# A change to a kernel

A Trainium2 kernel in Tile for eight cores. Each change is traced through the code before it is run; then its result is given, and at the end why.

## The inputs

From the reference program:

~~~python
kernel_name = 'mk_xattn_ffn_d1_seqx_r8_e2d1ea'
~~~

The reference program's inputs, by name, type and shape, before any split over the cores:

~~~text
x: bfloat16 [4, 256, 128]
ctx_768: bfloat16 [4, 1601, 96]
L0_xattn_Wq: bfloat16 [128, 512]
L0_xattn_Wk: bfloat16 [96, 512]
L0_xattn_Wv: bfloat16 [96, 512]
L0_xattn_Wo: bfloat16 [512, 128]
L0_xattn_bo: bfloat16 [128]
L0_ffn_router_w: bfloat16 [128, 8]
L0_ffn_router_b: bfloat16 [8]
L0_ffn_sw1: bfloat16 [128, 256]
L0_ffn_sb1: bfloat16 [256]
L0_ffn_sw2: bfloat16 [256, 128]
L0_ffn_sb2: bfloat16 [128]
L0_ffn_rw1: bfloat16 [8, 128, 256]
L0_ffn_rb1: bfloat16 [8, 256]
L0_ffn_rw2: bfloat16 [8, 256, 128]
L0_ffn_rb2: bfloat16 [8, 128]
~~~

## The kernel

This version passes the check below. Lines that stand in the diff are not repeated here, as marked.

~~~python
from concourse import mybir
import concourse.bass as bass
ACT = mybir.ActivationFunctionType
# ... lines 4 to 9 stand in the diff
    return {"x": (b, "hbm", None), "ctx_768": (b, None, None)}
def kernel(tc, ins, outs):
    nc = tc.nc
    out = outs[0][:, :, :]
# ... lines 14 to 247 stand in the diff
~~~

## The check

Each version is built for the chip and then run in the instruction-level simulator with its race detector on. The run must end, and the outputs must be finite and agree with the reference within bounds. A version can fail by a data race, a semaphore race, a deadlock, NaN or inf, wrong values, a read of memory that it has not written, or a refusal by the build. The simulator fills memory that was never written with NaN and refuses most reads of bytes that still belong to an earlier tile. Tile gives a tile its slot at its first write; tiles of one tag take their slots in the order in which the code first writes them, while other ready work may be reordered; a deadlock over slots is found when the kernel is built. The race detector takes semaphore waits and drains, with what follows from them, as order. Queue order serves between TensorE's matmuls and transposes, except in the row-tile case below; on another engine it does not order a compute instruction's write after an earlier compute instruction's read, whatever the distance. It also counts as data races, when nothing orders them, two engines on one PSUM bank and 32-partition quadrant, reads included; two matmuls from different row tiles of one tiling mode into one bank and quadrant; and two Pool instructions in which different Q7 cores both read or both write the same 16 partitions, the cores being counted from each operand's start partition. A wait on an engine's compute instruction covers its earlier compute instructions. Most reads of SBUF or PSUM bytes last written under another tensor's name are refused, padding included.

## Change 1, to the kernel above

~~~diff
--- before.py
+++ after.py
@@ -4,6 +4,7 @@
 ALU = mybir.AluOpType
 BF = mybir.dt.bfloat16
 F32 = mybir.dt.float32
+U32 = mybir.dt.uint32
 AX = mybir.AxisListType
 def input_shard_spec():
     b = ("core_a", "core_b")
@@ -14,234 +15,373 @@
     ins = {k: v[tuple(slice(None) for _ in v.shape)] for k, v in ins.items()}
     x_d = ins["x"][0]
     c_d = ins["ctx_768"][0]
-    NT = 13
     KL = 65
     with (
         tc.sbuf_pool(name="w", bufs=1) as wp,
         tc.sbuf_pool(name="es", bufs=3) as ep,
         tc.psum_pool(name="big", bufs=2) as big,
-        tc.psum_pool(name="op", bufs=1) as op,
-        tc.psum_pool(name="misc", bufs=2) as misc,
+        tc.psum_pool(name="opa", bufs=1) as opa,
+        tc.psum_pool(name="opb", bufs=1) as opb,
+        tc.psum_pool(name="yp", bufs=1) as yp,
+        tc.psum_pool(name="mp", bufs=1) as mp,
     ):
         mine = wp.tile([128, 128], BF, name="mine")
         every = wp.tile([128, 8, 128], BF, name="every")
-        with tc.collective(replica_groups=[list(range(8))], shared_outs=[every[:]], sems=1) as cc:
+        def sb(name, shape, dt=BF):
+            return wp.tile(shape, dt, name=name)
+        with tc.collective(replica_groups=[list(range(8))], shared_outs=[every[:]], sems=1) as cc, tc.manual_schedule():
             (recv,) = cc.sems
-            nc.scalar.preload_act_table_set("natural_log_exp_and_others")
-            x_sb = wp.tile([128, 128], BF, name="x_sb")
-            ctx = wp.tile([128, 12, 96], BF, name="ctx")
-            ctxl = wp.tile([KL, 96], BF, name="ctxl")
-            wq = wp.tile([128, 512], BF, name="wq")
-            wk = wp.tile([96, 512], BF, name="wk")
-            wv = wp.tile([96, 512], BF, name="wv")
-            wo = wp.tile([128, 4, 128], BF, name="wo")
-            bo = wp.tile([1, 128], BF, name="bo")
-            rw = wp.tile([128, 8], BF, name="rw")
-            rb = wp.tile([1, 8], BF, name="rb")
-            w1 = wp.tile([128, 9, 256], BF, name="w1")
-            w2 = wp.tile([128, 9, 256], BF, name="w2")
-            b1 = wp.tile([9, 256], BF, name="b1")
-            b2 = wp.tile([1, 9, 128], BF, name="b2")
-            nc.sync.dma_start(out=x_sb[:], in_=x_d)
-            nc.scalar.dma_start(out=ctx[:], in_=c_d[0:1536].rearrange("(p t) c -> p t c", t=12))
-            nc.sync.dma_start(out=wq[:], in_=ins["L0_xattn_Wq"])
-            nc.scalar.dma_start(out=wk[:], in_=ins["L0_xattn_Wk"])
-            nc.sync.dma_start(out=ctxl[:], in_=c_d[1536:1601])
-            nc.sync.dma_start(out=wv[:], in_=ins["L0_xattn_Wv"])
-            nc.sync.dma_start(out=wo[:], in_=ins["L0_xattn_Wo"].rearrange("(j p) d -> p j d", p=128))
-            nc.sync.dma_start(out=bo[:], in_=ins["L0_xattn_bo"].unsqueeze(0))
-            nc.sync.dma_start(out=w1[:, 0, :], in_=ins["L0_ffn_sw1"])
-            nc.sync.dma_start(out=w1[:, 1:9, :], in_=ins["L0_ffn_rw1"].rearrange("e d h -> d e h"))
-            nc.sync.dma_start(out=w2[:, 0, :], in_=ins["L0_ffn_sw2"].rearrange("(p k) d -> p (k d)", k=2))
-            nc.sync.dma_start(out=w2[:, 1:9, :], in_=ins["L0_ffn_rw2"].rearrange("e (p k) d -> p e (k d)", k=2))
-            nc.sync.dma_start(out=rw[:], in_=ins["L0_ffn_router_w"])
-            nc.sync.dma_start(out=rb[:], in_=ins["L0_ffn_router_b"].unsqueeze(0))
-            nc.sync.dma_start(out=b1[0:1, :], in_=ins["L0_ffn_sb1"].unsqueeze(0))
-            nc.sync.dma_start(out=b1[1:9, :], in_=ins["L0_ffn_rb1"])
-            nc.sync.dma_start(out=b2[:, 0, :], in_=ins["L0_ffn_sb2"].unsqueeze(0))
-            nc.sync.dma_start(out=b2[:, 1:9, :], in_=ins["L0_ffn_rb2"].unsqueeze(0))
-            ident = wp.tile([128, 128], BF, name="ident")
-            nc.gpsimd.memset(ident[:], 0.0)
-            nc.gpsimd.affine_select(out=ident[:], in_=ident[:], compare_op=ALU.not_equal, fill=1.0,
-                                    base=0, pattern=[[-1, 128]], channel_multiplier=1)
-            ident32 = wp.tile([128, 128], F32, name="ident32")
-            nc.gpsimd.tensor_copy(out=ident32[:], in_=ident[:])
-            rw32 = wp.tile([128, 8], F32, name="rw32")
-            nc.gpsimd.tensor_copy(out=rw32[:], in_=rw[:])
-            ones1 = wp.tile([1, 128], BF, name="ones1")
-            nc.gpsimd.memset(ones1[:], 1.0)
-            eps = wp.tile([128, 1], F32, name="eps")
-            nc.gpsimd.memset(eps[:], 1e-5)
-            ind = wp.tile([9, 9, 128], BF, name="ind")
-            nc.gpsimd.memset(ind[:], 0.0)
-            nc.gpsimd.affine_select(out=ind[:], in_=ind[:], compare_op=ALU.not_equal, fill=1.0,
-                                    base=0, pattern=[[-1, 9], [0, 128]], channel_multiplier=1)
-            ctx1 = wp.tile([128, 13, 97], BF, name="ctx1")
-            nc.gpsimd.memset(ctx1[:, :, 96:97], 1.0)
-            nc.gpsimd.tensor_copy(out=ctx1[:, 0:12, 0:96], in_=ctx[:])
-            nc.gpsimd.tensor_copy(out=ctx1[0:KL, 12, 0:96], in_=ctxl[:])
-            def layernorm(src, dst, tag):
-                st = wp.tile([128, 6], F32, name="st" + tag)
-                mv = wp.tile([128, 2], F32, name="mv" + tag)
-                rs = wp.tile([128, 2], F32, name="rs" + tag)
-                nc.vector.bn_stats(out=st[:], in_=src)
-                nc.vector.bn_aggr(out=mv[:], in_=st[:])
-                nc.scalar.activation(out=rs[:, 0:1], in_=mv[:, 1:2], func=ACT.Ln, bias=eps[:])
-                nc.scalar.activation(out=rs[:, 1:2], in_=rs[:, 0:1], func=ACT.Exp, scale=-0.5)
-                nc.vector.tensor_scalar(out=dst, in0=src, scalar1=mv[:, 0:1], scalar2=rs[:, 1:2],
-                                        op0=ALU.subtract, op1=ALU.mult)
-            xn = wp.tile([128, 128], BF, name="xn")
-            layernorm(x_sb[:], xn[:], "a")
-            wkT = wp.tile([128, 4, 96], BF, name="wkT")
-            ps = misc.tile([128, 4, 96], BF, tag="m")
+            V, A, T, P, S = nc.vector, nc.scalar, nc.tensor, nc.gpsimd, nc.sync
+            A.preload_act_table_set("natural_log_exp_and_others")
+            x_sb = sb("x_sb", [128, 128])
+            ctx = sb("ctx", [128, 12, 96])
+            ctxl = sb("ctxl", [KL, 96])
+            wq = sb("wq", [128, 512])
+            wk = sb("wk", [96, 512])
+            wv = sb("wv", [96, 512])
+            wo = sb("wo", [128, 4, 128])
+            bo = sb("bo", [1, 128])
+            bob = sb("bob", [128, 128])
+            rw = sb("rw", [128, 8])
+            rb = sb("rb", [1, 8])
+            w1 = sb("w1", [128, 9, 256])
+            w2 = sb("w2", [128, 9, 256])
+            b1 = sb("b1", [9, 256])
+            b2 = sb("b2", [1, 9, 128])
+            cv = c_d[0:1536].rearrange("(p t) c -> p t c", t=12)
+            S.dma_start(out=x_sb[:], in_=x_d)
+            S.dma_start(out=wk[:], in_=ins["L0_xattn_Wk"])
+            S.dma_start(out=wq[:], in_=ins["L0_xattn_Wq"])
+            S.dma_start(out=ctx[:, 0:4, :], in_=cv[:, 0:4, :])
+            S.dma_start(out=ctx[:, 4:12, :], in_=cv[:, 4:12, :])
+            S.dma_start(out=ctxl[:], in_=c_d[1536:1601])
+            S.dma_start(out=wv[:], in_=ins["L0_xattn_Wv"])
+            S.dma_start(out=wo[:], in_=ins["L0_xattn_Wo"].rearrange("(j p) d -> p j d", p=128))
+            S.dma_start(out=bo[:], in_=ins["L0_xattn_bo"].unsqueeze(0))
+            S.dma_start(out=bob[:], in_=ins["L0_xattn_bo"].unsqueeze(0).to_broadcast([128, 128]))
+            S.dma_start(out=rw[:], in_=ins["L0_ffn_router_w"])
+            S.dma_start(out=rb[:], in_=ins["L0_ffn_router_b"].unsqueeze(0))
+            S.dma_start(out=b1[0:1, :], in_=ins["L0_ffn_sb1"].unsqueeze(0))
+            S.dma_start(out=b1[1:9, :], in_=ins["L0_ffn_rb1"])
+            S.dma_start(out=b2[:, 0, :], in_=ins["L0_ffn_sb2"].unsqueeze(0))
+            S.dma_start(out=b2[:, 1:9, :], in_=ins["L0_ffn_rb2"].unsqueeze(0))
+            S.dma_start(out=w1[:, 0, :], in_=ins["L0_ffn_sw1"])
+            S.dma_start(out=w1[:, 1:9, :], in_=ins["L0_ffn_rw1"].rearrange("e d h -> d e h"))
+            S.dma_start(out=w2[:, 0, :], in_=ins["L0_ffn_sw2"].rearrange("(p k) d -> p (k d)", k=2))
+            S.dma_start(out=w2[:, 1:9, :], in_=ins["L0_ffn_rw2"].rearrange("e (p k) d -> p e (k d)", k=2))
+            warm = sb("warm", [128, 512])
+            V.memset(warm[:], 0.0)
+            eps = sb("eps", [128, 1], F32)
+            V.memset(eps[:], 1e-5)
+            ones = sb("ones", [128, 128])
+            V.memset(ones[:], 1.0)
+            onesd = sb("onesd", [128, 128])
+            V.memset(onesd[:], 1.0 / 128)
+            ident = sb("ident", [128, 128])
+            P.memset(ident[:], 0.0)
+            P.affine_select(out=ident[:], in_=ident[:], compare_op=ALU.not_equal, fill=1.0,
+                            base=0, pattern=[[-1, 128]], channel_multiplier=1)
+            ones1 = ones[0:1, :]
+            ctx1 = sb("ctx1", [128, 13, 97])
+            P.memset(ctx1[:, :, 96:97], 1.0)
+            iota = sb("iota", [128, 8], F32)
+            P.iota(iota[:], pattern=[[1, 8]], base=0, channel_multiplier=0, allow_small_or_imprecise_dtypes=True)
+            P.tensor_copy(out=ctx1[:, 0:4, 0:96], in_=ctx[:, 0:4, :])
+            P.tensor_copy(out=ctx1[:, 4:12, 0:96], in_=ctx[:, 4:12, :])
+            P.tensor_copy(out=ctx1[0:KL, 12, 0:96], in_=ctxl[:])
+            ind = sb("ind", [9, 9, 128])
+            P.memset(ind[:], 0.0)
+            P.affine_select(out=ind[:], in_=ind[:], compare_op=ALU.not_equal, fill=1.0,
+                            base=0, pattern=[[-1, 9], [0, 128]], channel_multiplier=1)
+            rw32 = sb("rw32", [128, 8], F32)
+            rbh = sb("rbh", [1, 8])
+            P.tensor_scalar(out=rw32[:], in0=rw[:], scalar1=0.5, scalar2=None, op0=ALU.mult)
+            P.tensor_scalar(out=rbh[:], in0=rb[:], scalar1=0.5, scalar2=None, op0=ALU.mult)
+            xb = sb("xb", [128, 128], F32)
+            P.tensor_tensor(out=xb[:], in0=x_sb[:], in1=bob[:], op=ALU.add)
+            def dummy(tile, n, w=512):
+                for _ in range(n):
+                    T.matmul(tile[:, 0, 0:w], lhsT=warm[:, 0:128], rhs=warm[:, 0:w], start=True, stop=True)
+            st = sb("st", [128, 6], F32)
+            mv = sb("mv", [128, 2], F32)
+            rs = sb("rs", [128, 2], F32)
+            xn = sb("xn", [128, 128])
+            V.bn_stats(out=st[:], in_=x_sb[:])
+            V.bn_aggr(out=mv[:], in_=st[:])
+            A.activation(out=rs[:, 0:1], in_=mv[:, 1:2], func=ACT.Ln, bias=eps[:])
+            A.activation(out=rs[:, 1:2], in_=rs[:, 0:1], func=ACT.Exp, scale=-0.5)
+            V.tensor_scalar(out=xn[:], in0=x_sb[:], scalar1=mv[:, 0:1], scalar2=rs[:, 1:2],
+                            op0=ALU.subtract, op1=ALU.mult)
+            wm = big.tile([128, 2, 512], F32, tag="s", name="wm")
+            dummy(wm, 6)
+            wkT = sb("wkT", [128, 4, 96])
+            wk_ps = yp.tile([128, 4, 96], BF, tag="y", name="wk_ps")
             for j in range(4):
-                nc.tensor.transpose(ps[:, j, :], wk[:, j * 128:(j + 1) * 128], ident[0:96, 0:96])
-            nc.vector.tensor_copy(out=wkT[:], in_=ps[:])
-            xnT = wp.tile([128, 128], BF, name="xnT")
-            ps = misc.tile([128, 128], BF, tag="m")
-            nc.tensor.transpose(ps[:], xn[:], ident[:])
-            nc.vector.tensor_copy(out=xnT[:], in_=ps[:])
-            qT = wp.tile([128, 4, 128], BF, name="qT")
-            ps = misc.tile([128, 4, 128], F32, tag="m")
+                T.transpose(wk_ps[:, j, :], wk[:, j * 128:(j + 1) * 128], ident[0:96, 0:96])
+            A.copy(out=wkT[:], in_=wk_ps[:])
+            xnT = sb("xnT", [128, 128])
+            xn_ps = opa.tile([128, 128], BF, tag="o", name="xn_ps")
+            T.transpose(xn_ps[:], xn[:], ident[:])
+            V.tensor_copy(out=xnT[:], in_=xn_ps[:])
+            dummy(wm, 1, 256)
+            qT = sb("qT", [128, 4, 128])
+            q_ps = opb.tile([128, 4, 128], F32, tag="o", name="q_ps")
             for j in range(4):
-                nc.tensor.matmul(ps[:, j, :], lhsT=wq[:, j * 128:(j + 1) * 128], rhs=xnT[:], start=(j == 0), stop=(j == 3))
-            nc.vector.tensor_copy(out=qT[:], in_=ps[:])
-            ctxT = wp.tile([96, 13, 128], BF, name="ctxT")
-            for g, (a, b) in enumerate(((0, 4), (4, 8), (8, 13))):
-                ps = big.tile([96, 8, 128], BF, tag="s")
+                T.matmul(q_ps[:, j, :], lhsT=wq[:, j * 128:(j + 1) * 128], rhs=xnT[:], start=(j == 0), stop=(j == 3))
+            V.tensor_copy(out=qT[:, 0, :], in_=q_ps[:, 0, :])
+            A.copy(out=qT[:, 1, :], in_=q_ps[:, 1, :])
+            ctxT = sb("ctxT", [96, 13, 128])
+            c_ps = mp.tile([96, 8, 128], BF, tag="m", name="c_ps")
+            for t in range(4):
+                T.transpose(c_ps[:, t, :], ctx[:, t, :], ident[:])
+            V.tensor_copy(out=ctxT[:, 0, :], in_=c_ps[:, 0, :])
+            A.copy(out=ctxT[:, 1:3, :], in_=c_ps[:, 1:3, :])
+            qp = sb("qp", [96, 2, 512])
+            def qprime(g, pool):
+                ps = pool.tile([96, 512], F32, tag="o", name=f"qp_ps{g}")
+                for j in range(4):
+                    pr = 2 * g + j % 2
+                    r = slice(64 * (j // 2), 64 * (j // 2) + 64)
+                    T.matmul(ps[:, j * 128:(j + 1) * 128], lhsT=wkT[r, pr, :], rhs=qT[r, pr, :],
+                             start=(j == 0), stop=(j == 3))
+                return ps
+            ps = qprime(0, opa)
+            V.tensor_copy(out=qp[:, 0, 0:256], in_=ps[:, 0:256])
+            A.copy(out=qp[:, 0, 256:512], in_=ps[:, 256:512])
+            steps = [(0, (0,))] + [(0, (t, t + 1)) for t in range(1, 12, 2)]
+            steps += [(1, (t, t + 1)) for t in range(0, 12, 2)] + [(1, (12,))]
+            rows = lambda t: 128 if t < 12 else KL
+            s_t = {}
+            o_t = {}
+            def qk(i):
+                g, ts = steps[i]
+                s = big.tile([128, 2, 512], F32, tag="s", name=f"s{i}")
+                for a, t in enumerate(ts):
+                    T.matmul(s[0:rows(t), a, :], lhsT=ctxT[:, t, 0:rows(t)], rhs=qp[:, g, :], start=True, stop=True)
+                s_t[i] = s
+            def ex_(i):
+                g, ts = steps[i]
+                s = s_t[i]
+                es = ep.tile([128, 2, 4, 128], BF, tag="es", name=f"es{i}")
+                if len(ts) == 2 and ts[1] < 12:
+                    A.activation(out=es[:].rearrange("p a h t -> p (a h t)"), in_=s[:].rearrange("p a b -> p (a b)"),
+                                 func=ACT.Exp, scale=0.125)
+                else:
+                    for a, t in enumerate(ts):
+                        m = rows(t)
+                        A.activation(out=es[0:m, a].rearrange("p h t -> p (h t)"), in_=s[0:m, a, :], func=ACT.Exp, scale=0.125)
+                s_t[i] = es
+            def av(i):
+                g, ts = steps[i]
+                es = s_t[i]
+                for a, t in enumerate(ts):
+                    m = rows(t)
+                    for h in range(4):
+                        T.matmul(o_t[g][:, h * 97:h * 97 + 97], lhsT=es[0:m, a, h, :], rhs=ctx1[0:m, t, :],
+                                 start=(t == 0 and h == 0), stop=(t == 12 and h == 3))
+            wvT = sb("wvT", [128, 4, 96])
+            gm = sb("gm", [96, 8, 128])
+            gmc = sb("gmc", [96, 8, 128])
+            gsum = sb("gsum", [96, 8], F32)
+            xbc = sb("xbc", [128, 128], F32)
+            xhi = sb("xhi", [128, 128])
+            xlo = sb("xlo", [128, 128])
+            rden = sb("rden", [128, 8], F32)
+            on = sb("on", [128, 8, 96])
+            onT = sb("onT", [96, 8, 128])
+            hold = {}
+            def side_ctx(a, b):
                 for t in range(a, b):
                     if t < 12:
-                        nc.tensor.transpose(ps[:, t - a, :], ctx[:, t, :], ident[:])
+                        T.transpose(c_ps[:, t % 8, :], ctx[:, t, :], ident[:])
                     else:
-                        nc.tensor.transpose(ps[:, t - a, 0:KL], ctxl[:], ident[0:KL, 0:KL])
-                if b < 13:
-                    nc.vector.tensor_copy(out=ctxT[:, a:b, :], in_=ps[:, 0:b - a, :])
-                else:
-                    nc.vector.tensor_copy(out=ctxT[:, a:12, :], in_=ps[:, 0:12 - a, :])
-                    nc.vector.tensor_copy(out=ctxT[:, 12, 0:KL], in_=ps[:, 12 - a, 0:KL])
-            qp = wp.tile([96, 2, 512], BF, name="qp")
-            ps = big.tile([96, 2, 512], F32, tag="s")
+                        T.transpose(c_ps[:, t % 8, 0:KL], ctxl[:], ident[0:KL, 0:KL])
+            def side_gm(g):
+                gp = yp.tile([96, 4, 128], F32, tag="y", name=f"gp{g}")
+                for j in range(4):
+                    pr = 2 * g + j % 2
+                    r = slice(64 * (j // 2), 64 * (j // 2) + 64)
+                    T.matmul(gp[:, j, :], lhsT=wvT[r, pr, :], rhs=wo[r, pr, :], start=(j == 0), stop=(j == 3))
+                gs = slice(4 * g, 4 * g + 4)
+                V.tensor_copy(out=gm[:, gs, :], in_=gp[:])
+                V.tensor_reduce(out=gsum[:, gs], in_=gp[:], axis=AX.X, op=ALU.add)
+                V.tensor_scalar(out=gsum[:, gs], in0=gsum[:, gs], scalar1=1.0 / 128, scalar2=None, op0=ALU.mult)
+                V.tensor_tensor(out=gmc[:, gs, :], in0=gp[:], in1=gsum[:, gs].unsqueeze(2).to_broadcast([96, 4, 128]), op=ALU.subtract)
+            def norm_dve(g, a, b):
+                o4 = o_t[g][:, 0:388].rearrange("p (h c) -> p h c", c=97)
+                V.tensor_tensor(out=on[:, 4 * g + a:4 * g + b, :], in0=o4[:, a:b, 0:96],
+                                in1=rden[:, 4 * g + a:4 * g + b].unsqueeze(2).to_broadcast([128, b - a, 96]), op=ALU.mult)
+            def recip(g):
+                o4 = o_t[g][:, 0:388].rearrange("p (h c) -> p h c", c=97)
+                V.reciprocal(out=rden[:, 4 * g:4 * g + 4], in_=o4[:, :, 96])
+            def side(i):
+                nonlocal c_ps
+                if i == 0:
+                    c_ps = mp.tile([96, 8, 128], BF, tag="m", name="c_ps2")
+                    side_ctx(8, 13)
+                    V.tensor_copy(out=ctxT[:, 8:12, :], in_=c_ps[:, 0:4, :])
+                    V.tensor_copy(out=ctxT[:, 12, 0:KL], in_=c_ps[:, 4, 0:KL])
+                elif i == 1:
+                    V.tensor_copy(out=qT[:, 2:4, :], in_=q_ps[:, 2:4, :])
+                elif i == 2:
+                    hold["q1"] = qprime(1, opb)
+                    V.tensor_copy(out=qp[:, 1, :], in_=hold["q1"][:])
+                    wps = yp.tile([128, 4, 96], BF, tag="y", name="wv_ps")
+                    for j in range(4):
+                        T.transpose(wps[:, j, :], wv[:, j * 128:(j + 1) * 128], ident[0:96, 0:96])
+                    V.tensor_copy(out=wvT[:], in_=wps[:])
+                elif i == 3:
+                    side_gm(0)
+                elif i == 4:
+                    side_gm(1)
+                    st2 = sb("st2", [128, 6], F32)
+                    mv2 = sb("mv2", [128, 2], F32)
+                    V.bn_stats(out=st2[:], in_=xb[:])
+                    V.bn_aggr(out=mv2[:], in_=st2[:])
+                    V.tensor_scalar(out=xbc[:], in0=xb[:], scalar1=mv2[:, 0:1], scalar2=None, op0=ALU.subtract)
+                    V.tensor_copy(out=xhi[:], in_=xbc[:])
+                    V.tensor_tensor(out=xlo[:], in0=xbc[:], in1=xhi[:], op=ALU.subtract)
+                elif i == 6:
+                    recip(0)
+                    norm_dve(0, 0, 4)
+                elif i == 8:
+                    hold["t0"] = mp.tile([96, 4, 128], BF, tag="m", name="t0")
+                    for j in range(4):
+                        T.transpose(hold["t0"][:, j, :], on[:, j, :], ident[:])
+                    V.tensor_copy(out=onT[:, 0:4, :], in_=hold["t0"][:])
+                elif i == 9:
+                    y = hold["y"] = yp.tile([128, 128], F32, tag="y", name="y")
+                    T.matmul(y[:], lhsT=xhi[:], rhs=ident[:], start=True, stop=False)
+                    T.matmul(y[:], lhsT=xlo[:], rhs=ident[:], start=False, stop=False)
+                    for j in range(4):
+                        T.matmul(y[:], lhsT=gmc[:, j, :], rhs=onT[:, j, :], start=False, stop=False)
+            qk(0)
+            V.tensor_copy(out=ctxT[:, 3, :], in_=c_ps[:, 3, :])
+            qk(1)
+            side_ctx(4, 8)
+            V.tensor_copy(out=ctxT[:, 4:8, :], in_=c_ps[:, 4:8, :])
+            n = len(steps)
+            for i in range(n):
+                ex_(i)
+                if i + 2 < n:
+                    qk(i + 2)
+                if i == 0:
+                    o_t[0] = opa.tile([128, 512], F32, tag="o", name="o0")
+                if i == 7:
+                    o_t[1] = opb.tile([128, 512], F32, tag="o", name="o1")
+                av(i)
+                side(i)
+            y = hold["y"]
+            recip(1)
+            norm_dve(1, 0, 2)
+            for h in (2, 3):
+                A.activation(out=on[:, 4 + h, :], in_=o_t[1][:, h * 97:h * 97 + 96], func=ACT.Copy, scale=rden[:, 4 + h:5 + h])
+            hq = []
+            for g in range(2):
+                h_ = big.tile([128, 2, 2, 256], F32, tag="s", name=f"hq{g}")
+                for c in range(2):
+                    for k in range(2):
+                        e0 = 1 + 4 * g + 2 * c
+                        T.matmul(h_[:, c, k, :], lhsT=b1[:, k::2], rhs=ind[:, e0:e0 + 2, :], start=(k == 0), stop=False)
+                hq.append(h_)
+            tp = mp.tile([96, 4, 128], BF, tag="m", name="t1")
+            for j in range(4):
+                T.transpose(tp[:, j, :], on[:, 4 + j, :], ident[:])
+            V.tensor_copy(out=onT[:, 4:6, :], in_=tp[:, 0:2, :])
+            A.copy(out=onT[:, 6:8, :], in_=tp[:, 2:4, :])
+            for j in range(4, 8):
+                T.matmul(y[:], lhsT=gmc[:, j, :], rhs=onT[:, j, :], start=False, stop=(j == 7))
+            sq = sb("sq", [128, 128])
+            A.activation(out=sq[:], in_=y[:], func=ACT.Square)
+            var = opa.tile([128, 512], F32, tag="o", name="var")
+            T.matmul(var[:, 0:128], lhsT=onesd[:], rhs=sq[:], start=True, stop=True)
+            lnv = sb("lnv", [128, 128], F32)
+            rsb = sb("rsb", [128, 128], F32)
+            A.activation(out=lnv[:], in_=var[:, 0:128], func=ACT.Ln, bias=eps[:])
+            A.activation(out=rsb[:], in_=lnv[:], func=ACT.Exp, scale=-0.5)
+            A.preload_act_table_set("gelu_and_others")
+            xmT = sb("xmT", [128, 128])
+            xmT32 = sb("xmT32", [128, 128], F32)
+            V.tensor_tensor(out=xmT32[:], in0=y[:], in1=rsb[:], op=ALU.mult)
+            V.tensor_copy(out=xmT[:], in_=xmT32[:])
+            fin = opb.tile([128, 4, 128], F32, tag="o", name="fin")
+            T.matmul(fin[:, 0, :], lhsT=ones1, rhs=bo[:], start=True, stop=False)
+            T.matmul(fin[:, 0, :], lhsT=ones1, rhs=b2[:, 0, :], start=False, stop=False)
+            T.matmul(fin[:, 0, :], lhsT=ident[:], rhs=x_sb[:], start=False, stop=False)
             for j in range(8):
-                par, pr = j // 4, j % 4
-                r = slice(64 * par, 64 * par + 64)
-                nc.tensor.matmul(ps[:, par, pr * 128:(pr + 1) * 128], lhsT=wkT[r, pr, :], rhs=qT[r, pr, :],
-                                 start=(pr == 0), stop=(pr == 3))
-            nc.vector.tensor_copy(out=qp[:, 0, :], in_=ps[:, 0, :])
-            nc.scalar.copy(out=qp[:, 1, :], in_=ps[:, 1, :])
-            o_ps = op.tile([128, 2, 512], F32, tag="o")
-            for t in range(NT):
-                m = 128 if t < 12 else KL
-                s = big.tile([128, 2, 512], F32, tag="s")
-                for g in range(2):
-                    nc.tensor.matmul(s[0:m, g, :], lhsT=ctxT[:, t, 0:m], rhs=qp[:, g, :], start=True, stop=True)
-                es = ep.tile([128, 8, 128], BF, tag="es")
-                nc.scalar.activation(out=es[0:m], in_=s[0:m].rearrange("p a b -> p (a b)"), func=ACT.Exp, scale=0.125)
-                for j in range(8):
-                    nc.tensor.matmul(o_ps[:, j // 4, (j % 4) * 97:(j % 4) * 97 + 97], lhsT=es[0:m, j, :], rhs=ctx1[0:m, t, :],
-                                     start=(t == 0 and j % 4 == 0), stop=(t == NT - 1 and j % 4 == 3))
-            wvT = wp.tile([128, 4, 96], BF, name="wvT")
-            ps = misc.tile([128, 4, 96], BF, tag="m")
-            for j in range(4):
-                nc.tensor.transpose(ps[:, j, :], wv[:, j * 128:(j + 1) * 128], ident[0:96, 0:96])
-            nc.vector.tensor_copy(out=wvT[:], in_=ps[:])
-            gm = wp.tile([96, 8, 128], BF, name="gm")
-            for par in range(2):
-                ps = misc.tile([96, 4, 128], F32, tag="m")
-                r = slice(64 * par, 64 * par + 64)
-                for pr in range(4):
-                    nc.tensor.matmul(ps[:, pr, :], lhsT=wvT[r, pr, :], rhs=wo[r, pr, :], start=(pr == 0), stop=(pr == 3))
-                nc.vector.tensor_copy(out=gm[:, par * 4:par * 4 + 4, :], in_=ps[:])
-            rden = wp.tile([128, 2, 4], F32, name="rden")
-            on = wp.tile([128, 8, 96], BF, name="on")
-            onT = wp.tile([96, 8, 128], BF, name="onT")
-            x2 = wp.tile([128, 128], F32, name="x2")
-            o4 = o_ps[:, :, 0:388].rearrange("p a (h c) -> p a h c", c=97)
-            for g in range(2):
-                nc.vector.reciprocal(out=rden[:, g, :], in_=o4[:, g, :, 96])
-            for g in range(2):
-                nc.vector.tensor_tensor(out=on[:, g * 4:g * 4 + 4, :], in0=o4[:, g, :, 0:96],
-                                        in1=rden[:, g, :].unsqueeze(2).to_broadcast([128, 4, 96]), op=ALU.mult)
-            ps = misc.tile([96, 8, 128], BF, tag="m")
-            for j in range(8):
-                nc.tensor.transpose(ps[:, j, :], on[:, j, :], ident[:])
-            nc.vector.tensor_copy(out=onT[:, 0:4, :], in_=ps[:, 0:4, :])
-            nc.scalar.copy(out=onT[:, 4:8, :], in_=ps[:, 4:8, :])
-            y = misc.tile([128, 128], F32, tag="m")
-            nc.tensor.matmul(y[:], lhsT=ones1[:], rhs=bo[:], start=True, stop=False)
-            for j in range(8):
-                nc.tensor.matmul(y[:], lhsT=onT[:, j, :], rhs=gm[:, j, :], start=False, stop=(j == 7))
-            nc.vector.tensor_tensor(out=x2[:], in0=y[:], in1=x_sb[:], op=ALU.add)
-            xm = wp.tile([128, 128], F32, name="xm")
-            layernorm(x2[:], xm[:], "b")
-            nc.scalar.preload_act_table_set("gelu_and_others")
-            xmT = wp.tile([128, 128], BF, name="xmT")
-            xmT32 = wp.tile([128, 128], F32, name="xmT32")
-            ps = misc.tile([128, 128], F32, tag="m")
-            nc.tensor.transpose(ps[:], xm[:], ident32[:])
-            nc.vector.tensor_copy(out=xmT[:], in_=ps[:])
-            nc.vector.tensor_copy(out=xmT32[:], in_=ps[:])
-            lg = misc.tile([128, 8], F32, tag="m")
-            nc.tensor.matmul(lg[:], lhsT=ones1[:], rhs=rb[:], start=True, stop=False)
-            nc.tensor.matmul(lg[:], lhsT=xmT32[:], rhs=rw32[:], start=False, stop=True)
-            m8 = wp.tile([128, 8], F32, name="m8")
-            lgs = wp.tile([128, 8], F32, name="lgs")
-            nc.vector.tensor_copy(out=lgs[:], in_=lg[:])
-            nc.vector.max(out=m8[:], in_=lgs[:])
-            th = wp.tile([128, 8], F32, name="th")
-            dl = wp.tile([128, 8], F32, name="dl")
-            nc.vector.tensor_scalar(out=dl[:], in0=lgs[:], scalar1=m8[:, 0:1], scalar2=0.5, op0=ALU.subtract, op1=ALU.mult)
-            nc.scalar.activation(out=th[:], in_=dl[:], func=ACT.Tanh)
-            nu = wp.tile([128, 8], F32, name="nu")
-            de = wp.tile([128, 8], F32, name="de")
-            ex = wp.tile([128, 8], F32, name="ex")
-            su = wp.tile([128, 2], F32, name="su")
-            wt = wp.tile([128, 8], F32, name="wt")
-            nc.vector.tensor_scalar(out=de[:], in0=th[:], scalar1=-1.0, scalar2=1.0, op0=ALU.mult, op1=ALU.add)
-            nc.vector.reciprocal(out=de[:], in_=de[:])
-            nc.vector.scalar_tensor_tensor(out=ex[:], in0=th[:], scalar=1.0, in1=de[:], op0=ALU.add, op1=ALU.mult,
-                                           accum_out=su[:, 0:1])
-            nc.vector.reciprocal(out=su[:, 1:2], in_=su[:, 0:1])
-            nc.vector.tensor_scalar(out=nu[:], in0=lgs[:], scalar1=m8[:, 1:2], scalar2=su[:, 1:2], op0=ALU.is_ge, op1=ALU.mult)
-            nc.vector.tensor_tensor(out=wt[:], in0=nu[:], in1=ex[:], op=ALU.mult)
-            acc = [wp.tile([128, 128], F32, name=f"acc{i}") for i in range(8)]
-            hs = wp.tile([128, 2, 128], BF, name="hs")
-            hp = misc.tile([128, 2, 128], F32, tag="m")
+                T.matmul(fin[:, 0, :], lhsT=onT[:, j, :], rhs=gm[:, j, :], start=False, stop=False)
             for k in range(2):
-                nc.tensor.matmul(hp[:, k, :], lhsT=b1[:, k::2], rhs=ind[:, 0, :], start=(k == 0), stop=False)
+                T.matmul(fin[:, 2 + k, :], lhsT=b1[:, k::2], rhs=ind[:, 0, :], start=False, stop=False)
+            lg = opa.tile([128, 512], F32, tag="o", name="lg")
+            T.matmul(lg[:, 0:8], lhsT=ones1, rhs=rbh[:], start=True, stop=False)
+            T.matmul(lg[:, 0:8], lhsT=xmT32[:], rhs=rw32[:], start=False, stop=True)
+            lgs = sb("lgs", [128, 8], F32)
+            m8 = sb("m8", [128, 8], F32)
+            mi = sb("mi", [128, 8], U32)
+            mf = sb("mf", [128, 2], F32)
+            mk = sb("mk", [128, 8], F32)
+            th = sb("th", [128, 8], F32)
+            de = sb("de", [128, 8], F32)
+            exn = sb("exn", [128, 8], F32)
+            su = sb("su", [128, 2], F32)
+            wt = sb("wt", [128, 8], F32)
+            V.tensor_copy(out=lgs[:], in_=lg[:, 0:8])
+            V.max(out=m8[:], in_=lgs[:])
+            A.activation(out=th[:], in_=lgs[:], func=ACT.Tanh, bias=m8[:, 0:1], scale=-1.0)
+            V.max_index(out=mi[:], in_max=m8[:], in_values=lgs[:])
+            V.tensor_copy(out=mf[:], in_=mi[:, 0:2])
+            V.tensor_scalar(out=mk[:], in0=iota[:], scalar1=mf[:, 0:1], scalar2=None, op0=ALU.is_equal)
+            V.scalar_tensor_tensor(out=mk[:], in0=iota[:], scalar=mf[:, 1:2], in1=mk[:], op0=ALU.is_equal, op1=ALU.add)
+            V.tensor_scalar(out=de[:], in0=th[:], scalar1=1.0, scalar2=None, op0=ALU.add)
+            V.reciprocal(out=de[:], in_=de[:])
+            V.scalar_tensor_tensor(out=exn[:], in0=th[:], scalar=1.0, in1=de[:], op0=ALU.subtract, op1=ALU.mult,
+                                   accum_out=su[:, 0:1])
+            V.reciprocal(out=su[:, 1:2], in_=su[:, 0:1])
+            V.scalar_tensor_tensor(out=wt[:], in0=exn[:], scalar=su[:, 1:2], in1=mk[:], op0=ALU.mult, op1=ALU.mult)
+            he = sb("he", [128, 4, 2, 2, 128])
+            hs = sb("hs", [128, 2, 128])
+            prod = sb("prod", [128, 8, 128])
+            def up(c):
+                h_ = hq[c // 2]
+                for e2 in range(2):
+                    for k in range(2):
+                        T.matmul(h_[:, c % 2, k, e2 * 128:(e2 + 1) * 128], lhsT=w1[:, 1 + 2 * c + e2, k::2], rhs=xmT[:],
+                                 start=False, stop=(e2 == 1 and k == 1))
+            o2 = {}
+            def down(c):
+                if c == 0:
+                    o2[0] = opa.tile([128, 4, 128], F32, tag="o", name="o2a")
+                if c == 2:
+                    o2[1] = mp.tile([128, 4, 128], F32, tag="m", name="o2b")
+                o_ = o2[c // 2]
+                if c % 2 == 0:
+                    T.matmul(o_[:], lhsT=ones1, rhs=b2[:, 1 + 2 * c:5 + 2 * c, :], start=True, stop=False)
+                for e2 in range(2):
+                    for k in range(2):
+                        T.matmul(o_[:, 2 * (c % 2) + e2, :], lhsT=he[:, c, k, e2, :], rhs=w2[:, 1 + 2 * c + e2, k * 128:(k + 1) * 128],
+                                 start=False, stop=(e2 == 1 and k == 1))
+            def comb(c):
+                V.tensor_tensor(out=prod[:, 2 * c:2 * c + 2, :], in0=o2[c // 2][:, 2 * (c % 2):2 * (c % 2) + 2, :],
+                                in1=wt[:, 2 * c:2 * c + 2].unsqueeze(2).to_broadcast([128, 2, 128]), op=ALU.mult)
+            def acc(c, last=False):
+                for e2 in range(2):
+                    T.matmul(fin[:, 0, :], lhsT=ident[:], rhs=prod[:, 2 * c + e2, :], start=False, stop=(last and e2 == 1))
+            for c in range(4):
+                up(c)
             for k in range(2):
-                nc.tensor.matmul(hp[:, k, :], lhsT=w1[:, 0, k::2], rhs=xmT[:], start=False, stop=(k == 1))
-            nc.scalar.activation(out=hs[:], in_=hp[:], func=ACT.Gelu)
-            o2s = misc.tile([128, 128], F32, tag="m")
-            nc.tensor.matmul(o2s[:], lhsT=ones1[:], rhs=b2[:, 0, :], start=True, stop=False)
+                T.matmul(fin[:, 2 + k, :], lhsT=w1[:, 0, k::2], rhs=xmT[:], start=False, stop=False)
+            for c in range(4):
+                A.activation(out=he[:, c].rearrange("p k e t -> p (k e t)"), in_=hq[c // 2][:, c % 2].rearrange("p k x -> p (k x)"), func=ACT.Gelu)
+            A.activation(out=hs[:].rearrange("p k t -> p (k t)"), in_=fin[:, 2:4, :].rearrange("p k t -> p (k t)"), func=ACT.Gelu)
+            for c in range(4):
+                down(c)
+                comb(c)
+                if c >= 1:
+                    acc(c - 1)
             for k in range(2):
-                nc.tensor.matmul(o2s[:], lhsT=hs[:, k, :], rhs=w2[:, 0, k * 128:(k + 1) * 128], start=False, stop=(k == 1))
-            nc.vector.tensor_tensor(out=acc[0][:], in0=o2s[:], in1=x2[:], op=ALU.add)
-            o2 = op.tile([128, 2, 512], F32, tag="o")
-            for g in range(2):
-                nc.tensor.matmul(o2[:, g, :], lhsT=ones1[:], rhs=b2[:, 1 + 4 * g:5 + 4 * g, :], start=True, stop=False)
-            he = wp.tile([128, 2, 8, 128], BF, name="he")
-            for g in range(2):
-                hq = big.tile([128, 2, 512], F32, tag="s")
-                for k in range(2):
-                    nc.tensor.matmul(hq[:, k, :], lhsT=b1[:, k::2], rhs=ind[:, 1 + 4 * g:5 + 4 * g, :], start=True, stop=False)
-                for e4 in range(4):
-                    e = 4 * g + e4
-                    for k in range(2):
-                        nc.tensor.matmul(hq[:, k, e4 * 128:(e4 + 1) * 128], lhsT=w1[:, 1 + e, k::2], rhs=xmT[:],
-                                         start=False, stop=(e4 == 3))
-                for e2 in range(2):
-                    nc.scalar.activation(out=he[:, :, 4 * g + 2 * e2:4 * g + 2 * e2 + 2, :],
-                                         in_=hq[:, :, e2 * 256:(e2 + 1) * 256].rearrange("p k (e t) -> p k e t", t=128), func=ACT.Gelu)
-                for e4 in range(4):
-                    e = 4 * g + e4
-                    for k in range(2):
-                        nc.tensor.matmul(o2[:, g, e4 * 128:(e4 + 1) * 128], lhsT=he[:, k, e, :], rhs=w2[:, 1 + e, k * 128:(k + 1) * 128],
-                                         start=False, stop=(e4 == 3 and k == 1))
-                for e4 in range(4):
-                    e = 4 * g + e4
-                    dst = mine if e == 7 else acc[e + 1]
-                    nc.vector.scalar_tensor_tensor(out=dst[:], in0=o2[:, g, e4 * 128:(e4 + 1) * 128], scalar=wt[:, e:e + 1],
-                                                   in1=acc[e][:], op0=ALU.mult, op1=ALU.add)
+                T.matmul(fin[:, 0, :], lhsT=hs[:, k, :], rhs=w2[:, 0, k * 128:(k + 1) * 128], start=False, stop=False)
+            acc(3, True)
+            V.tensor_copy(out=mine[:], in_=fin[:, 0, :])
             cc.remote_dma_broadcast_einops(every[:], mine[:], remote_sem=recv, repeat="R (a b) f -> S (R a) b f", sizes={"b": 8})
             cc.wait_inc(recv, 16, acquire=[every[:]])
         nc.sync.dma_start(out=out.rearrange("b (x c) f -> (b x) (c f)", c=8), in_=every[:].rearrange("x c f -> x (c f)"))
~~~

### Trace

1. The diff, in order.
   - Adds `U32`; drops `NT`.
   - PSUM pools become `big` (2 slots) and `opa`, `opb`, `yp`, `mp` (1 slot each). `tc.manual_schedule()` is entered.
   - DMAs all go to the sync queue; adds `bob`; splits `ctx`.
   - Adds `warm`, `onesd`, `iota`, halved `rw32`/`rbh`, and `xb`. Dummy matmuls write `wm`.
   - `qprime(g, pool)` replaces the two-bank `ps` of Q'. Heads are regrouped by `pr = 2 * g + j % 2`.
   - Attention runs as 14 `steps` over g, with side work in `side(i)`. `side_gm(g)` builds `gm` and `gmc`.
   - The second layernorm is done transposed in `y`/`var`.
   - Router uses `max_index`. Expert outputs are accumulated in `fin`; `mine` is copied from it.

2. PSUM space. A `big` slot is 2 x 512 x 4 = 4096 bytes, two banks, so 4 banks. `opa`, `opb`, `yp` and `mp` tiles are at most 2048 bytes, one bank each. The total is 8 of 8 banks, so it fits.

3. Slot order.
   - `opa`: `xn_ps`, `qp_ps0`, `o0`, `var`, `lg`, `o2a`. `opb`: `q_ps`, `qp_ps1`, `o1`, `fin`. `yp`: `wk_ps`, `wv_ps`, `gp0`, `gp1`, `y`. `mp`: `c_ps`, `c_ps2`, `t0`, `t1`, `o2b`.
   - Does a successor need its predecessor to stay alive? `q_ps` is last read in `side(1)` and `qp_ps1` is first written in `side(2)`. `o0` is last read in `side(6)`, before `var`. `lg` is read into `lgs` before `down(0)`. `t1` is drained before `down(2)`.
   - In `big`, `s{i+2}` takes the slot of `s{i}` after `ex_(i)`; `wm` is followed by `s1`. No cycle appears.

4. Step indices. Step 0 is `(0,(0,))`; steps 1 to 6 cover t=1..12 of g=0; steps 7 to 12 cover t=0..11 of g=1; step 13 is `(1,(12,))`. `qk(7)` is issued at i=5 and needs `qp[:, 1, :]`, written in `side(2)`. At i=0 `qk(2)` reads `ctxT` t=3,4, which are copied before the loop. At i=3 `qk(5)` reads t=9,10, written by `side(0)`. At i=6 `av` takes t=12 with 65 rows, and `es[0:65]` was written. Every read has a prior writer.

5. Q' in `qprime`. The old lines wrote `ps[:, par, pr * 128:...]` with `r = slice(64 * par, 64 * par + 64)`, so the lower rows went to bank 0 and the upper rows to bank 1. The new lines are:
   `ps = pool.tile([96, 512], F32, tag="o", ...)`
   `r = slice(64 * (j // 2), 64 * (j // 2) + 64)`
   `T.matmul(ps[:, j * 128:(j + 1) * 128], lhsT=wkT[r, pr, :], rhs=qT[r, pr, :], ...)`.
   By hand for g=0: j=0 has pr=0, rows 0..63, bytes 0..511; j=1 has pr=1, rows 0..63, bytes 512..1023; j=2 has pr=0, rows 64..127, bytes 1024..1535; j=3 has pr=1, rows 64..127, bytes 1536..2047. All four land in the one bank of `opa`, partitions 0..95, quadrants 0 to 2.

6. Is j=1 ordered before j=2? Both have K=64 and 96 output columns, hence the same tiling mode, with row tiles starting at 0 and 64. The Trainium skill's PSUM page says different row tiles cannot access the same PSUM bank at once, that software must synchronise them, and that such a pair raises the collision error. The check counts it as a race and grants TensorE queue order except across row tiles.
   - A wait that drains j=1 would be needed. j=2 reads `wkT[64:128, 0]` and `qT[64:128, 0]`. These come from ScalarE and VectorE copies whose earlier halves j=0 already needed, and neither copy follows j=1.
   - The bank is the same tile, with no reader between. Nothing printed puts a semaphore between j=1 and j=2, and per-tile tracking leaves two TensorE instructions to queue order. The suspicion stands.

7. `side_gm` repeats it: the old loop took a fresh tile per `par`, the new one writes `gp[:, j, :]` for rows 0..63 at j=0,1 and 64..127 at j=2,3 in the single `yp` bank. `qprime(1, opb)` repeats it also.

8. Do other shared banks mix row tiles? The `hq` bias matmul has K=9 and its successors K=128; `fin` mixes K=1 and K=128; `y` mixes K=128 and K=96; `lg` mixes K=1 and K=128. These differ in tiling mode and all start at row 0, so the stated rule does not count them.

9. Two engines on one bank. `q_ps` is read by VectorE (`qT[:, 0]`) and ScalarE (`qT[:, 1]`), likewise `c_ps`, `ps` of Q', `t1` and `o1`. Tile serialises a same-bank pair of two engines within a tensor, so these close.

10. Accumulation bits. In `qprime` and `q_ps`, only j=0 has start, and later columns find clear bits and overwrite. `fin[:, 0, :]` starts the bank; `fin[:, 2 + k, :]` follows without start on clear columns. `h_` starts each bank `c` with k=0, then k=1 overwrites. `o0` and `o1` start at h=0 of t=0. These starts are sound.

11. Values. With halved logits, `th = tanh(m/2 - l/2)`, and `exn = (th-1)/(th+1)` equals minus exp(l-m). The sum has the same sign, so the ratio is positive. `mk` adds two equalities with the top-two indices. `xhi`+`xlo` transposed plus the `gmc` terms gives the centred residual, and `onesd` averages its squares over d. `fin` gathers x, `bo`, attention, shared expert and weighted experts. The algebra agrees.

12. Operands. Pool touches only SBUF (`ctx1`, `rw32`, `rbh`, `xb`). `gp` is the only PSUM input of its VectorE ops. `prod` and `he` are SBUF operands for TensorE. No matmul output exceeds 512 fp32. No refusal is visible.

13. Weighing. Slots and values close; the row-tile conflict of steps 5 to 7 does not depend on the schedule, since j=1 and j=2 are neighbours on TensorE with no wait between. It is met first at `qprime(0, opa)`. The forecast is a data race, on a PSUM bank.

Verdict before the run: it fails with a data race (chance of passing: 6 in 100).

### Result

The version failed with a data race.

~~~text
concourse.bass_interp.WorkerRaceCondition: Worker process crashed during simulation: 1 (exit code 1), 2 (exit code 1), 3 (exit code 1), 4 (exit code 1), 5 (exit code 1), 6 (exit code 1), 7 (exit code 1), 8 (exit code 1)
Worker 1 raised bass_rust.PsumBankConflict: PSUM bank conflict (core 0): PE WRITE(qp_ps0_234) and the earlier PE WRITE(qp_ps0_234) both use PSUM bank 4, partitions 0-31, and nothing orders them: the earlier instruction is PE instruction #44 and engine PE is only synchronized with PE instructions through #32. PSUM collision: two Tensor Engine matmuls from different row tiles (stationary operands at SBUF partitions 0 and 64, tiling mode 64x128) write the same PSUM bank quadrant (partitions 0-95 and 0-95) without ordering. The PE array runs different row tiles of one tiling mode concurrently; on  [cut]
Prior Instruction I-236 :  PE Matmult wait:S[Activation_88]>=4 out=[dt.float32@qp_ps0_234_set+128:[[512, 96], [1, 128]]] in=[dt.bfloat16@qT_217_set+128:[[512, 64], [1, 128]], dt.bfloat16@wkT_205_set+96:[[384, 64], [1, 96]]] start_tensor_calc=False stop_tensor_calc=False tile_size=(64, 128) tile_position=(0, 0) ldweights=False  layer=timed_kernel
Current Instruction I-237 :  PE Matmult out=[dt.float32@qp_ps0_234_set+256:[[512, 96], [1, 128]]] in=[dt.bfloat16@qT_217_set+32768:[[512, 64], [1, 128]], dt.bfloat16@wkT_205_set+24576:[[384, 64], [1, 96]]] start_tensor_calc=False stop_tensor_calc=False tile_size=(64, 128) tile_position=(64, 0) ldweights=False  layer=timed_kernel
Prior Instruction Traceback:
File "kernel.py", line 148, in kernel
ps = qprime(0, opa)
File "kernel.py", line 145, in qprime
T.matmul(ps[:, j * 128:(j + 1) * 128], lhsT=wkT[r, pr, :], rhs=qT[r, pr, :],
~~~

## Why change 1 failed

Another version passed the same check. Against the failing version (the hunks that bear on the fault; 4 others are left out):

~~~diff
--- before.py
+++ after.py
@@ -137,17 +137,18 @@
             V.tensor_copy(out=ctxT[:, 0, :], in_=c_ps[:, 0, :])
             A.copy(out=ctxT[:, 1:3, :], in_=c_ps[:, 1:3, :])
             qp = sb("qp", [96, 2, 512])
-            def qprime(g, pool):
-                ps = pool.tile([96, 512], F32, tag="o", name=f"qp_ps{g}")
-                for j in range(4):
-                    pr = 2 * g + j % 2
-                    r = slice(64 * (j // 2), 64 * (j // 2) + 64)
-                    T.matmul(ps[:, j * 128:(j + 1) * 128], lhsT=wkT[r, pr, :], rhs=qT[r, pr, :],
-                             start=(j == 0), stop=(j == 3))
-                return ps
-            ps = qprime(0, opa)
-            V.tensor_copy(out=qp[:, 0, 0:256], in_=ps[:, 0:256])
-            A.copy(out=qp[:, 0, 256:512], in_=ps[:, 256:512])
+            def qprime(g, pools):
+                res = []
+                for par, (pool, tag) in enumerate(pools):
+                    ps = pool.tile([96, 2, 128], F32, tag=tag, name=f"qp_ps{g}{par}")
+                    r = slice(64 * par, 64 * par + 64)
+                    for k in range(2):
+                        T.matmul(ps[:, k, :], lhsT=wkT[r, 2 * g + k, :], rhs=qT[r, 2 * g + k, :], start=(k == 0), stop=(k == 1))
+                    res.append(ps)
+                return res
+            ps = qprime(0, ((opa, "o"), (opb, "o")))
+            V.tensor_copy(out=qp[:, 0, 0:256], in_=ps[0][:].rearrange("p a b -> p (a b)"))
+            A.copy(out=qp[:, 0, 256:512], in_=ps[1][:].rearrange("p a b -> p (a b)"))
             steps = [(0, (0,))] + [(0, (t, t + 1)) for t in range(1, 12, 2)]
             steps += [(1, (t, t + 1)) for t in range(0, 12, 2)] + [(1, (12,))]
             rows = lambda t: 128 if t < 12 else KL
@@ -197,16 +198,20 @@
                     else:
                         T.transpose(c_ps[:, t % 8, 0:KL], ctxl[:], ident[0:KL, 0:KL])
             def side_gm(g):
-                gp = yp.tile([96, 4, 128], F32, tag="y", name=f"gp{g}")
-                for j in range(4):
-                    pr = 2 * g + j % 2
-                    r = slice(64 * (j // 2), 64 * (j // 2) + 64)
-                    T.matmul(gp[:, j, :], lhsT=wvT[r, pr, :], rhs=wo[r, pr, :], start=(j == 0), stop=(j == 3))
-                gs = slice(4 * g, 4 * g + 4)
-                V.tensor_copy(out=gm[:, gs, :], in_=gp[:])
-                V.tensor_reduce(out=gsum[:, gs], in_=gp[:], axis=AX.X, op=ALU.add)
-                V.tensor_scalar(out=gsum[:, gs], in0=gsum[:, gs], scalar1=1.0 / 128, scalar2=None, op0=ALU.mult)
-                V.tensor_tensor(out=gmc[:, gs, :], in0=gp[:], in1=gsum[:, gs].unsqueeze(2).to_broadcast([96, 4, 128]), op=ALU.subtract)
+                gps = []
+                for par, (pool, tag) in enumerate(((yp, "y"), (mp, "m"))):
+                    gp = pool.tile([96, 2, 128], F32, tag=tag, name=f"gp{g}{par}")
+                    r = slice(64 * par, 64 * par + 64)
+                    for k in range(2):
+                        T.matmul(gp[:, k, :], lhsT=wvT[r, 2 * g + k, :], rhs=wo[r, 2 * g + k, :], start=(k == 0), stop=(k == 1))
+                    gps.append(gp)
+                for par in range(2):
+                    gs = slice(4 * g + 2 * par, 4 * g + 2 * par + 2)
+                    gp = gps[par]
+                    V.tensor_copy(out=gm[:, gs, :], in_=gp[:])
+                    V.tensor_reduce(out=gsum[:, gs], in_=gp[:], axis=AX.X, op=ALU.add)
+                    V.tensor_scalar(out=gsum[:, gs], in0=gsum[:, gs], scalar1=1.0 / 128, scalar2=None, op0=ALU.mult)
+                    V.tensor_tensor(out=gmc[:, gs, :], in0=gp[:], in1=gsum[:, gs].unsqueeze(2).to_broadcast([96, 2, 128]), op=ALU.subtract)
             def norm_dve(g, a, b):
                 o4 = o_t[g][:, 0:388].rearrange("p (h c) -> p h c", c=97)
                 V.tensor_tensor(out=on[:, 4 * g + a:4 * g + b, :], in0=o4[:, a:b, 0:96],
@@ -224,8 +229,9 @@
                 elif i == 1:
                     V.tensor_copy(out=qT[:, 2:4, :], in_=q_ps[:, 2:4, :])
                 elif i == 2:
-                    hold["q1"] = qprime(1, opb)
-                    V.tensor_copy(out=qp[:, 1, :], in_=hold["q1"][:])
+                    q1 = qprime(1, ((opb, "o"), (mp, "m")))
+                    for par in range(2):
+                        V.tensor_copy(out=qp[:, 1, 256 * par:256 * par + 256], in_=q1[par][:].rearrange("p a b -> p (a b)"))
                     wps = yp.tile([128, 4, 96], BF, tag="y", name="wv_ps")
                     for j in range(4):
                         T.transpose(wps[:, j, :], wv[:, j * 128:(j + 1) * 128], ident[0:96, 0:96])
~~~

`qprime(0, opa)` puts four matmuls into one `opa` tile of 512 fp32 per partition, exactly one bank. With `r = slice(64 * (j // 2), 64 * (j // 2) + 64)`, j=1 reads `wkT` and `qT` at partitions 0-63 and j=2 at 64-127. I-236 writes offset 128 from `tile_position=(0, 0)`; I-237 writes offset 256 from `tile_position=(64, 0)`. Both use tiling mode 64x128, bank 4 and partitions 0-95. I-237 carries no wait, and PE is synchronized with itself only through #32, before #44, so nothing orders the pair.

The deciding rule is in the message and in the Trainium skill's PSUM page: different row tiles may not access one bank at the same time, and software must order them. The old code gave each `par` its own bank: `ps[:, par, ...]` for Q', a fresh `misc` tile for `gm`.

The repair's `for par, (pool, tag) in enumerate(pools)` gives each row half a tile in another pool, and `side_gm` does the same with `yp` and `mp`. That is a cure. The fault is real on the chip too: the page records error 1004 for such writes at four or more fp32 columns, and these write 128.

The trace in hindsight. Steps 5 and 6 decided it: rows 0-63 at j=1, rows 64-127 at j=2, one bank, no wait between. The message names exactly this pair, in `qp_ps0`.

Step 8 is false where it says that all its pairs differ in tiling mode: the message gives the 96 output columns a tile of 128, and a contraction over 96 rows likewise takes a 128-row tile, so K=96 and K=128 in `y` share a mode. Its list for `fin` also leaves out K=9 (`b1[:, k::2]`) and K=96 (`onT`). All of these operands do start at row 0, so no two row tiles meet and its conclusion stands. 

The second site, step 7's `side_gm` and `qprime(1, opb)`, was not run; the passing version splits both by `par`. The result settles step 6's doubt whether Tile would add a wait: it did not.

To carry over. When matmuls with a 64-row contraction are regrouped into one PSUM tile, check the start partition of each stationary operand: neighbours at partitions 0 and 64 in one tiling mode that write one bank and quadrant must be kept apart, for instance by different banks, or by a wait or an explicit drain between them.
